# A change to a kernel

A Trainium2 kernel in raw Bass. Each change is traced through the code before it is run; then its result is given, and at the end why.

## The inputs

The reference program's inputs, by name, type and shape:

~~~text
x: float32 [64, 128, 512]
ctx_2048: float32 [64, 128, 512]
mask_BxS2_bk0: bool [64, 128]
L0_ffn_G: float32 [512, 8]
L0_ffn_gate_w: float32 [8, 64, 512]
L0_ffn_up_w: float32 [8, 64, 512]
L0_ffn_down_w: float32 [8, 512, 64]
L0_ffn_lora_A: float32 [8, 16, 512]
L0_ffn_lora_B: float32 [8, 512, 16]
~~~

## The kernel

This version passes the check below. Parts that the changes do not touch are left out, as marked.

~~~python
from contextlib import ExitStack
import numpy as np
import concourse.bass as bass
from concourse import mybir
F32 = mybir.dt.float32
F32R = mybir.dt.float32r
BF16 = mybir.dt.bfloat16
I32 = mybir.dt.int32
U32 = mybir.dt.uint32
U8 = mybir.dt.uint8
ALU = mybir.AluOpType
ACT = mybir.ActivationFunctionType
AX = mybir.AxisListType
B, S, D = 64, 128, 512
P = 128
KD = D // P
E, FE, R = 8, 64, 16
# ... lines 18 to 21 left out
TB = 4
NB = B // TB
# ... lines 24 to 29 left out
XW, SHIFT, RSTD, W1, ROW1, W2, ROW2, TOKEN = 520, 512, 513, 514, 515, 516, 517, 518
ZW = D + XW
NQ = TOK // P + EP - 1
GU = 2 * FE + R
WE = KD * GU
Q = FE // 2
KG = 3 * Q
assert 2 * R == Q
BA = 10
# ... lines 39 to 44 left out
EARLY_GROUPS = -(-KA // GB)
assert COVER <= NQ
GP = 32
SEG = 3 * E
SWEEP = B + 2
# ... lines 50 to 60 stand in the diff
CW = CT + KD * (S + E)
RO, RS = 9, 12
RI = RO + RS
IDENT, BEFORE, BASE, ROW0, LAST0, IOTA, NEXT, PART, SIGN, LOW, IDS, STRIPS, PACK = np.cumsum(
    [0, P, P, 2 * E, 2 * E, 2 * E, E, SEG, 1, 1, 1, TB, 2 * E]).tolist()
NCONST = PACK + len(GROUPS)
def xattn_moe(nc, x, cc, mask, wg, dn, dn_rest, g, consts, out):
    with ExitStack() as stack:
        def sb_of(held, name, shape, dt=F32):
            return held.enter_context(nc.sbuf_tensor(name, [P] + shape, dt))
        def sb(name, shape, dt=F32):
            return sb_of(stack, name, shape, dt)
        def sem(name):
            return stack.enter_context(nc.semaphore(name))
# ... lines 75 to 77 left out
        rd_ps = [stack.enter_context(nc.psum_tensor(f"rd{i}", [P, 1024], F32)) for i in range(2)]
        RD, RG = 256, 768
        xT_ps, sc_ps, pT_ps, rt_ps = bank0, bank1, bank2, bank3
        GMEAN, TABLES, OVER, PROD, STRIP = 128, (64, 256), 448, 0, 128
        hT_ps, gu_ps = (bank0, bank1), (bank2, rd_ps[0][:, 512:1024])
        gT_ps, y_ps = rd_ps[0][:, 0:512], (rd_ps[1][:, 0:512], rd_ps[1][:, 512:1024])
        wg_sb = sb("wg_sb", [E, WE])
        dn_a, dn_b = sb("dn_a", [E, WE], F32R), sb("dn_b", [E, WE], F32R)
        wg_flat, a_flat, b_flat = (w[:].rearrange("p e f -> p (e f)") for w in (wg_sb, dn_a, dn_b))
        g_sb, g_mean = sb("g_sb", [KD, E]), sb("g_mean", [E])
        g_strip, g_parts = sb("g_strip", [KD, GP]), sb("g_parts", [S])
        const_sb = sb("const_sb", [NCONST])
# ... lines 90 to 96 stand in the diff
        hT = sb("hT", [2, KD, P])
        avg = hT[:, 0, 0, :]
        th, gg = sb("th", [2, FE]), sb("gg", [2, KG])
        ggT_a, ggT_b = sb("ggT_a", [2, P], F32R), sb("ggT_b", [2, P], F32R)
        Z = 16
        counts, filled, n_blocks = sb("counts", [2, E], I32), sb("filled", [2, E], I32), sb("n_blocks", [2, E], I32)
        left_i, total127, filled128 = sb("left_i", [2, E], I32), sb("total127", [2, E]), sb("filled128", [2, E])
# ... lines 104 to 110 left out
        with ExitStack() as sweep:
# ... lines 112 to 114 left out
            mask_sb, any_sb = sb_of(sweep, "mask_sb", [S], U8), sb_of(sweep, "any_sb", [1])
            bias, valid = sb_of(sweep, "bias", [S + E], BF16), sb_of(sweep, "valid", [B])
# ... lines 117 to 132 left out
        def rows_of(q):
            slot = q % RI
            return z_own[:, slot, :] if slot < RO else z_shared[:, slot - RO, :]
        x1_rows = nc.dram_tensor("x1_rows", (ROWS, XW), F32).ap()
        z_rows = nc.dram_tensor("z_rows", (ROWS, ZW), F32).ap()
        x_loaded = [sem(f"x_loaded{i}") for i in range(RX)]
        cc_loaded = [sem(f"cc_loaded{i}") for i in range(RC)]
# ... lines 140 to 146 stand in the diff
        any_ready, valid_done, valid_ready, bias_ready = map(sem, ("any_ready", "valid_done", "valid_ready", "bias_ready"))
        masked_ready, prob_ready, rinv_ready = map(sem, ("masked_ready", "prob_ready", "rinv_ready"))
        pT_done, pT_ready, readout_done, x1_ready = map(sem, ("pT_done", "pT_ready", "readout_done", "x1_ready"))
        avg_set, mean_done, mean_ready, g_centred = map(sem, ("avg_set", "mean_done", "mean_ready", "g_centred"))
        strips_done, strips_ready, prod_done, prod_ready, part_ready = map(
            sem, ("strips_done", "strips_ready", "prod_done", "prod_ready", "part_ready"))
        after_set, dn_hi_set = sem("after_set"), sem("dn_hi_set")
        top_ready, which_ready, pair_ready, gap_step, turn_step, lexp_ready, hot_ready = map(
            sem, ("top_ready", "which_ready", "pair_ready", "gap_step", "turn_step", "lexp_ready", "hot_ready"))
        lsum_ready, linv_ready, count_done, place_ready, row_ready, token_ready, weight_ready = map(
            sem, ("lsum_ready", "linv_ready", "count_done", "place_ready", "row_ready", "token_ready", "weight_ready"))
        x1_scattered = [sem(f"x1_scattered{i}") for i in range(RE // TB)]
        total_done, tab_set, tab_step, table_ready, tabT_done, tabT_ready = map(
            sem, ("total_done", "tab_set", "tab_step", "table_ready", "tabT_done", "tabT_ready"))
        over_step, lanes_done, skip_ready = sem("over_step"), sem("lanes_done"), sem("skip_ready")
# ... lines 162 to 170 stand in the diff
        def down_rows(i):
            return slice(0, P) if i % 2 == 0 else slice(KG, P)
        def left(q, ring):
            return 16 * (q // ring)
# ... lines 175 to 181 left out
        def in_sweep(t, stage):
            return 0 <= t - stage < B
# ... lines 184 to 191 left out
        def _(sp):
            def load_x(n):
                if n >= RX:
                    sp.wait_ge(x1_ready, n - RX + 1)
                sp.dma_start(x_sb[:, n % RX, 0:D], x[n]).then_inc(x_loaded[n % RX], 16)
# ... lines 197 to 272 left out
        def _(pe):
            def turn_x(n):
                pe.wait_ge(xn_ready, n + 1)
                if n >= 1:
                    pe.wait_ge(xnT_ready, n)
                for k in range(KD):
                    mm = pe.transpose(xT_ps[:, k * P:(k + 1) * P], xn[:, n % 2, k * P:(k + 1) * P], ident)
                mm.then_inc(xT_done, 1)
# ... lines 281 to 283 left out
            def scores(n):
                pe.wait_ge(xnT_ready, n + 1)
                pe.wait_ge(cc_loaded[n % RC], 16 * (n // RC + 1))
                if n >= 1:
                    pe.wait_ge(masked_ready, n)
                    pe.wait_ge(part_ready, n)
                else:
                    pe.wait_ge(bias_ready, 2)
                    pe.wait_ge(before_ready, 1)
                pe.matmul(sc_ps[:, 0:S + E], tile_of[:, n:n + 1].broadcast_to([P, S]), bias[:], start=True, stop=False)
                for k in range(KD):
                    if k == KD // 2 and n >= 1:
                        turn_prob(n - 1)
                    mm = pe.matmul(sc_ps[:, 0:S + E], xnT[:, n % 2, k, :], by_feature(n, k, S + E), start=False, stop=(k == KD - 1))
                mm.then_inc(scores_done, 1)
            def strips_by_g(i):
                for n in (2 * i, 2 * i + 1):
                    pe.wait_ge(cc_loaded[n % RC], 16 * (n // RC + 1))
                if i == 0:
                    pe.wait_ge(g_centred, 2)
                else:
                    pe.wait_ge(x1_ready, 2 * i - 1)
                for k in range(0, KD, 2):
                    for j in range(4):
                        mm = pe.matmul(rd_ps[0][j * GP:(j + 1) * GP, STRIP:STRIP + S], g_strip[:, k + j % 2, :], by_feature(2 * i + j // 2, k + j % 2, S),
                                       start=(k == 0), stop=(k == KD - 2))
                mm.then_inc(strips_done, 1)
            def context_by_g(i):
                pe.wait_ge(strips_ready, i + 1)
                pe.matmul(rd_ps[0][:, PROD:PROD + 2 * E], g_parts[:], const_sb[:, STRIPS:STRIPS + 2 * E], start=True, stop=True).then_inc(prod_done, 1)
            def mean_g():
                pe.wait_ge(avg_set, 1)
                pe.wait_ge(g_loaded, 16)
                for k in range(KD):
                    mm = pe.matmul(pT_ps[:, GMEAN:GMEAN + E], avg, g_sb[:, k, :], start=(k == 0), stop=(k == KD - 1))
                mm.then_inc(mean_done, 1)
            def turn_prob(n):
                pe.wait_ge(prob_ready, n + 1)
                if n >= 1:
                    pe.wait_ge(pT_ready, n)
                pe.transpose(pT_ps[:, 0:S], prob[:, n % 2, :], ident).then_inc(pT_done, 1)
            def readout(n):
                pe.wait_ge(pT_ready, n + 1)
                pe.wait_ge(prod_ready, n // 2 + 1)
                if n >= 2:
                    pe.wait_ge(x1_ready, n - 1)
                pe.matmul(rd_ps[n % 2][:, RD:512], pT[:, n % 2, :], cc_sb[:, n % RC, 0:512 - RD], start=True, stop=True)
                pe.matmul(rd_ps[n % 2][:, 512:RG + E], pT[:, n % 2, :], cc_sb[:, n % RC, 512 - RD:CT], start=True, stop=True).then_inc(readout_done, 1)
            def add_rest(m):
                pe.wait_ge(place_ready, m + 1)
# ... lines 334 to 340 left out
            def rank(m):
                counted, chosen = rt_ps[:, 0:TB * 2 * E], hot[:, m % 2, :, :].rearrange("p b f -> p (b f)")
                pe.wait_ge(hot_ready, m + 1)
                if m == 0:
                    pe.wait_ge(before_ready, 3)
# ... lines 346 to 356 left out
            def total(m):
                add_rest(m - 1).then_inc(total_done, 1)
            def turn_table(i):
                (lo, hi), (first, last) = blocks_of(i), groups_of(i)
                pe.wait_ge(table_ready, 2 * i + 2)
                for k in range(4):
                    what = const_sb[:, PACK + first:PACK + last] if k < 2 else ident[:, lo:hi]
                    at = TABLES[i] + (k * (last - first) if k < 2 else 2 * (last - first) + (k - 2) * (hi - lo))
                    mm = pe.matmul(rt_ps[:, at:at + what.shape[1]], table[:, k:k + 1].broadcast_to([P, P]), what, start=False, stop=True, skip_group_check=True)
                mm.then_inc(tabT_done, 1)
# ... lines 367 to 400 stand in the diff
                else:
                    pe.wait_ge(row_loaded[q % RI], 16 * (q // RI + 1))
                if q >= 2:
                    pe.wait_ge(hT_ready, q - 1)
                for k in range(KD):
                    mm = pe.transpose(hT_ps[q % 2][:, k * P:(k + 1) * P], rows_of(q)[:, k * P:(k + 1) * P], ident)
                mm.then_inc(hT_done, 1)
            word = {}
            def expert_at(q):
                k, at = divmod(q, NQ)
                g = next(i for i, group in enumerate(GROUPS) if at in group)
                if q == 0:
                    pe.wait_ge(tabT_ready, 1)
                if q == KA:
                    pe.wait_ge(tabT_ready, 2)
# ... lines 416 to 421 stand in the diff
                    pe.wait_ge(gg_ready, q - 1)
                for k in range(KD):
                    mm = pe.matmul(gu_ps[q % 2][:, 0:GU], hT[:, q % 2, k, :], wg_flat[:, bass.ds(at + k * GU, GU)], start=(k == 0), stop=(k == KD - 1))
                mm.then_inc(gu_done, 1)
            def turn_gated(q):
                pe.wait_ge(gg_ready, q + 1)
                if q >= 1:
                    pe.wait_ge(lo_ready, q)
                pe.transpose(gT_ps[0:KG, 0:P], gg[:, q % 2, :], ident).then_inc(ggT_done, 1)
# ... lines 431 to 455 stand in the diff
                if gated is not None:
                    turn_gated(gated)
                if back is not None:
                    down(back, experts.pop(back))
                if t == RANKED:
                    rank(NB - 1)
                if t == SHARED:
# ... lines 463 to 465 left out
                if t == SKIP:
                    pe.wait_ge(over_step, 9)
                    pe.wait_ge(tabT_ready, 2)
                    pe.matmul(rt_ps[:, OVER:OVER + 2 * (COVER - KA)], ones[:], lanes[:].rearrange("p k q -> p (k q)"), start=False, stop=True, skip_group_check=True).then_inc(lanes_done, 1)
        @block.scalar
        def _(act):
            def keep_xT(n):
# ... lines 473 to 475 left out
                act.copy(xnT[:, n % 2, :, :], xT_ps[:].rearrange("p (k s) -> p k s", k=KD)).then_inc(xnT_ready, 1)
            def keep_pT(n):
# ... lines 478 to 480 left out
                act.activation(pT[:, n % 2, :], pT_ps[:, 0:S], ACT.Copy, scale=valid[:, n:n + 1]).then_inc(pT_ready, 1)
            def keep_strips(i):
# ... lines 483 to 485 left out
                act.copy(g_parts[:], rd_ps[0][:, STRIP:STRIP + S]).then_inc(strips_ready, 1)
            def keep_prod(i):
                slot = 2 * i % RC
                act.wait_ge(prod_done, i + 1)
                act.copy(cc_sb[:, slot:slot + 2, CG:CT], rd_ps[0][:, PROD:PROD + 2 * E].rearrange("p (n e) -> p n e", n=2)).then_inc(prod_ready, 1)
            def normalise_x(n):
# ... lines 492 to 498 left out
                act.activation(xn[:, n % 2, :], x_sb[:, n % RX, 0:D], ACT.Identity, scale=norm[:, m % 2, 0, b, 1:2],
                               bias=norm[:, m % 2, 0, b, 0:1]).then_inc(xn_ready, 1)
            def down_hi(i):
                act.wait_ge(dn_loaded, 16 * (i + 1))
                if i >= 2:
                    act.wait_ge(dn_ready, i - 1)
# ... lines 505 to 507 left out
                act.activation(dn_hi[own, i % 2, :].bitcast(F32R), dn_part(i)[own, :].bitcast(F32), ACT.Copy, scale=const_sb[own, SIGN:SIGN + 1]).then_inc(dn_hi_ready, 1)
            def down_same(i):
                act.wait_ge(dn_ready, i)
                act.copy(dn_part(i)[0:KG, :], dn_part(i - 1)[0:KG, :].bitcast(F32)).then_inc(dn_low_left, 1)
            def down_left(i):
                act.wait_ge(dn_hi_ready, i + 1)
                act.activation(dn_part(i).bitcast(F32), dn_part(i).bitcast(F32), ACT.Copy, scale=const_sb[:, LOW:LOW + 1]).then_inc(dn_low_left, 1)
            def softmax_exp(n):
# ... lines 516 to 519 left out
                act.activation(prob[:, n % 2, :], masked[:, n % 2, :], ACT.Exp, scale=-1.0, bias=rowmin[:, n % 2, :],
                               accum_out=rowsum[:, n % 2, :]).then_inc(prob_ready, 1)
            def keep_part(n):
                m, b = divmod(n, TB)
                act.wait_ge(scores_done, n + 1)
                act.activation(x_sb[:, n % RX, D:D + E], sc_ps[:, S:S + E], ACT.Copy, scale=std1[:, m % 2, b:b + 1]).then_inc(part_ready, 1)
            def router_exp(m):
# ... lines 527 to 532 stand in the diff
            act.wait_ge(const_loaded, 16)
            act.copy(tile_of[:], ident[:, 0:B]).then_inc(before_ready, 1)
            act.copy(before[:], const_sb[:, BEFORE:BEFORE + P]).then_inc(before_ready, 1)
            act.copy(base[:], const_sb[:, BASE:BASE + 2 * E]).then_inc(before_ready, 1)
            normalise_x(0)
            act.wait_ge(valid_done, 1)
            act.copy(valid[:], rt_ps[:, 0:B]).then_inc(valid_ready, 1)
            act.wait_ge(valid_ready, 1)
# ... lines 541 to 546 stand in the diff
                    keep_part(t - 1)
                if in_sweep(t, 2) and t % 2 == 0:
                    keep_prod((t - 2) // 2)
                if t + 2 in SUMS_AT:
                    down_hi(SUMS_AT.index(t + 2))
                if t in SUMS_AT:
                    i = SUMS_AT.index(t)
                    if i % 2 == 0:
                        down_left(i)
                    else:
                        down_same(i)
                if in_sweep(t, 0):
# ... lines 559 to 578 stand in the diff
                    act.wait_ge(t1_ready, q - 1)
                act.activation(th[:, q % 2, :], gu_ps[q % 2][:, 0:FE], ACT.Tanh, scale=0.5).then_inc(th_ready, 1)
            def gated_hi(q):
                act.wait_ge(ggT_done, q + 1)
# ... lines 583 to 595 stand in the diff
                if later is not None and later < NQ:
                    normalise(later)
                if t == SHARED - 1:
                    router_exp(NB - 1)
        @block.vector
        def _(dve):
            def early_stats(n):
# ... lines 603 to 605 left out
                dve.bn_stats(st1[:, n % 2, :], x_sb[:, n % RX, 0:D]).then_inc(st1_done, 1)
# ... lines 607 to 609 left out
            def stats_x(n):
# ... lines 611 to 614 left out
                dve.bn_stats(stats[:, (m - 1) % 2, 0, b, :], x_sb[:, n % RX, 0:D]).then_inc(x_stats, 1)
            def kinds(j):
                return slice(0 if j + 1 < NB else 1, 2)
            def moment_sums(j):
                of = stats[:, j % 2, kinds(j), :, :]
                if j + 1 < NB:
                    dve.wait_ge(x_stats, TB * j)
                dve.wait_ge(x1_stats, TB * j)
                if j == 1:
                    dve.wait_ge(early_step, 5 * len(early))
                else:
                    dve.wait_ge(norm_step, 3 * (j - 1))
                    dve.wait_ge(x_norm_ready, 2 * min(j - 1, NB - 2))
                dve.tensor_tensor(apart[:, kinds(j), :], of[:, :, :, 1], of[:, :, :, 4], ALU.subtract).then_inc(moment, 1)
                dve.tensor_tensor(means[:, kinds(j), :], of[:, :, :, 1], of[:, :, :, 4], ALU.add).then_inc(moment, 1)
                dve.tensor_tensor(sums[:, kinds(j), :], of[:, :, :, 2], of[:, :, :, 5], ALU.add).then_inc(moment, 1)
            def moment_square(j):
                dve.wait_ge(moment, MOMENTS * (j - 1) + 1)
                dve.scalar_tensor_tensor(out=apart[:, kinds(j), :], in0=apart[:, kinds(j), :], scalar=D / 4.0, in1=apart[:, kinds(j), :],
                                         op0=ALU.mult, op1=ALU.mult).then_inc(moment, 1)
            def moment_add(j):
                dve.wait_ge(moment, MOMENTS * (j - 1) + 4)
                dve.tensor_tensor(sums[:, kinds(j), :], sums[:, kinds(j), :], apart[:, kinds(j), :], ALU.add).then_inc(moment, 1)
            def moment_var(j):
                dve.wait_ge(moment, MOMENTS * (j - 1) + 5)
                dve.tensor_scalar(var[:, kinds(j), :], sums[:, kinds(j), :], 1.0 / D, EPS, ALU.mult, ALU.add).then_inc(moment, 1)
# ... lines 641 to 676 left out
            def stats_x1(n):
                m, b = divmod(n, TB)
                dve.wait_ge(x1_ready, n + 1)
                if m >= 2 and b == 0:
                    dve.wait_ge(moment, MOMENTS * (m - 1))
                dve.bn_stats(stats[:, (m + 1) % 2, 1, b, :], xe[:, n % RE, 0:D]).then_inc(x1_stats, 1)
# ... lines 683 to 691 left out
            def which_best(n):
                m, b = divmod(n, TB)
                dve.wait_ge(top_ready, n + 1)
                if m >= 2 and b == 0:
                    dve.wait_ge(pair_ready, m - 1)
                dve.max_index(which[:, m % 2, b, :], top[:, m % 2, b, :], xe[:, n % RE, D:D + E]).then_inc(which_ready, 1)
            def choose_pair(m):
                first, second = which[:, m % 2, :, 0], which[:, m % 2, :, 1]
                dve.wait_ge(which_ready, TB * m + TB)
                if m >= 1:
                    dve.wait_ge(turn_step, 2 * m)
                    dve.wait_ge(hot_ready, m)
                dve.tensor_tensor(pair[:, :, 0], first, second, ALU.min)
                dve.tensor_tensor(pair[:, :, 1], first, second, ALU.max)
                dve.tensor_tensor(turned[:], first, second, ALU.is_gt).then_inc(pair_ready, 1)
            def choose_hot(m):
                dve.wait_ge(pair_ready, m + 1)
                if m >= 2:
                    dve.wait_ge(count_done, m)
                dve.tensor_tensor(hot[:, m % 2, :, :].rearrange("p b (k e) -> p b k e", k=2),
                                  pair[:].rearrange("p b (k o) -> p b k o", o=1).broadcast_to([P, TB, 2, E]),
                                  const_sb[:, IOTA:IOTA + E].rearrange("p (b k e) -> p b k e", b=1, k=1).broadcast_to([P, TB, 2, E]),
                                  ALU.is_equal).then_inc(hot_ready, 1)
# ... lines 715 to 755 left out
            def early_scan():
                dve.wait_ge(tab_step, 2)
                dve.tensor_scalar(scan[0][:, :, Z:Z + E], filled[:], 1.0, None, ALU.mult).then_inc(tab_step, 1)
                dve.tensor_scalar(filled128[:], filled[:], -float(P), None, ALU.mult).then_inc(tab_step, 1)
# ... lines 760 to 768 left out
            def late_count():
                dve.wait_ge(tab_step, 19)
                dve.tensor_scalar(n_left[:], n_blocks[:], 1.0, None, ALU.mult).then_inc(tab_step, 1)
# ... lines 772 to 782 left out
            def keep_skip():
                dve.wait_ge(lanes_done, 1)
                dve.tensor_scalar(skip[:].rearrange("p k q -> p (k q)"), rt_ps[:, OVER:OVER + 2 * (COVER - KA)], q_here, float(ROWS),
                                  ALU.is_gt, ALU.mult).then_inc(skip_ready, 1)
            def keep_table(i):
# ... lines 788 to 790 left out
                dve.tensor_copy(packed[KEPT:KEPT + 1, :, first:last], rt_ps[KEPT:KEPT + 1, TABLES[i]:at].rearrange("p (k g) -> p k g", k=2))
                dve.tensor_copy(first_row[KEPT:KEPT + 1, :, lo:hi],
                                rt_ps[KEPT:KEPT + 1, at:at + 2 * (hi - lo)].rearrange("p (k q) -> p k q", k=2)).then_inc(tabT_ready, 1)
            dve.memset(zeros[:], 0.0)
            dve.memset(g_strip[:, :, E:GP], 0.0).then_inc(g_centred, 1)
            dve.memset(scan[0][:], 0.0).then_inc(tab_set, 1)
# ... lines 797 to 802 stand in the diff
            early_mean(1)
            mask_rows()
            for n in (2, 3):
                early_stats(n)
                early_mean(n)
            for t in range(SWEEP):
# ... lines 809 to 863 left out
                if t == 1:
                    dve.wait_ge(tab_set, 4)
                    dve.wait_ge(const_loaded, 16)
                    dve.tensor_copy(starts[:, :, 0:E], per_pass(ROW0, E)).then_inc(tab_set, 1)
                if in_sweep(t, 2):
                    best(t - 2)
                if t % TB == 2 and t // TB + 1 in range(2, NB):
                    x_norm(t // TB + 1)
                if in_sweep(t, 8) and (t - 8) % TB == 0:
# ... lines 873 to 886 stand in the diff
                return rows.rearrange("p (i c) -> p i c", c=Q)
            def gated(q):
                j = q % 2
                dve.wait_ge(th_ready, q + 1)
                if q >= 2:
                    dve.wait_ge(gg_ready, q - 1)
                dve.scalar_tensor_tensor(out=halves(t1[:, j, :])[:, 0:3:2, :], in0=halves(th[:, j, :]), scalar=1.0, in1=halves(gu_ps[j][:, 0:FE]),
                                         op0=ALU.add, op1=ALU.mult).then_inc(t1_ready, 1)
                dve.wait_ge(t1_ready, q + 1)
                if q >= 2:
# ... lines 897 to 910 stand in the diff
                dve.wait_ge(y_done, q + 1)
                if KA <= at < COVER:
                    dve.wait_ge(skip_ready, 1)
                    place_at = row[:, to:to + 1].bitcast(I32)
# ... lines 915 to 924 stand in the diff
                    gated_again(part)
                if back is not None:
                    add_expert(back)
                if t == RANKED + 1:
                    locate_place(NB - 1)
                    locate_row(NB - 1)
# ... lines 931 to 951 left out
        def _(pool):
            def early_norms(i):
# ... lines 954 to 959 left out
                pool.tensor_scalar(neg[:, 0, b], mv[:, m, b, 0], -1.0, None, ALU.mult).then_inc(early_step, 1)
                pool.wait_ge(early_step, done + 2)
                pool.tensor_tensor(norm[:, m, 0, b, 1], var[:, 0, b], nhalf[:, 0, b], ALU.pow).then_inc(early_step, 1)
# ... lines 963 to 969 left out
            def norms(m):
# ... lines 971 to 975 left out
                pool.tensor_scalar(neg[:, 1, :], means[:, 1, :], -0.5, None, ALU.mult).then_inc(norm_step, 1)
                pool.tensor_tensor(xe[:, own, RSTD], var[:, 1, :], nhalf[:, 1, :], ALU.pow).then_inc(norm_step, 1)
                pool.wait_ge(norm_step, 3 * m + 2)
                pool.tensor_tensor(xe[:, own, SHIFT], neg[:, 1, :], xe[:, own, RSTD], ALU.mult).then_inc(norm_step, 1)
            def number(m):
                own = slice(TB * m % RE, TB * m % RE + TB)
                pool.tensor_scalar(xe[:, own, TOKEN].bitcast(I32), const_sb[:, IDS:IDS + TB], float(TB * P * m), None, ALU.add).then_inc(token_ready, 1)
            def gaps(m):
# ... lines 984 to 988 left out
                pool.tensor_tensor(lexp[:, :, 0:E], mine, mine[:, :, 0:1].broadcast_to([P, TB, E]), ALU.subtract).then_inc(gap_step, 1)
                pool.wait_ge(gap_step, 2 * m + 1)
                pool.tensor_tensor(lexp[:, :, 0:E], lexp[:, :, 0:E], xe[:, own, RSTD:RSTD + 1].broadcast_to([P, TB, E]), ALU.mult).then_inc(gap_step, 1)
            def rows_at(row, at):
                return bass.IndirectOffsetOnAxis(ap=row[:, at:at + 1].bitcast(I32), axis=0)
            def turn_gaps(m):
                pool.wait_ge(gap_step, 2 * m + 2)
                pool.wait_ge(pair_ready, m + 1)
                pool.tensor_tensor(lexp[:, :, E], lexp[:, :, 1], turned[:], ALU.mult).then_inc(turn_step, 1)
                pool.wait_ge(turn_step, 2 * m + 1)
                pool.tensor_tensor(lexp[:, :, E + 1], lexp[:, :, 1], lexp[:, :, E], ALU.subtract).then_inc(turn_step, 1)
            def scatter_x1(n):
                m, row = n // TB, xe[:, n % RE, :]
                pool.wait_ge(row_ready, m + 1)
                pool.wait_ge(norm_step, 3 * m + 3)
                pool.wait_ge(token_ready, m + 1)
                pool.wait_ge(weight_ready, m + 1)
                pool.indirect_dma_start(out=x1_rows[:, :], out_offset=rows_at(row, ROW1), in_=row, in_offset=None,
                                        bounds_check=ROWS - 1, oob_is_err=False).then_inc(x1_scattered[m % (RE // TB)], 16)
            def down_parts(i):
# ... lines 1009 to 1014 stand in the diff
                if q < NQ:
                    pool.indirect_dma_start(out=z_rows[:, :], out_offset=rows_at(row, D + ROW2), in_=row, in_offset=None,
                                            bounds_check=ROWS - 1, oob_is_err=False).then_inc(row_left[q % RI], 16)
                else:
                    pool.indirect_dma_start(out=out[:, :], out_offset=rows_at(row, D + TOKEN), in_=row[:, D:2 * D], in_offset=None,
                                            bounds_check=TOK - 1, oob_is_err=False).then_inc(row_left[q % RI], 16)
# ... lines 1021 to 1027 left out
            def early_past():
                pool.wait_ge(tab_step, 7)
                pool.tensor_scalar(past[:, :, 0:E], scan[1][:, :, Z:Z + E], q_here, None, ALU.is_le).then_inc(tab_step, 1)
                pool.tensor_scalar(row_at[:, :, 0:E + 1], scan[1][:, :, Z - 1:Z + E], q_here, -float(P), ALU.subtract, ALU.mult).then_inc(tab_step, 1)
            def early_rows():
                pool.wait_ge(tab_step, 9)
                pool.tensor_tensor(row_at[:, :, 0:E + 1], row_at[:, :, 0:E + 1], starts[:, :, 0:E + 1], ALU.add).then_inc(tab_step, 1)
                pool.tensor_tensor(picked[:, :, 0:E], past[:, :, 0:E], const_sb[:, NEXT:NEXT + E].rearrange("p (k e) -> p k e", k=1).broadcast_to([P, 2, E]),
                                   ALU.mult).then_inc(tab_step, 1)
            def early_jump():
# ... lines 1038 to 1040 left out
                pool.tensor_tensor(jump[:, :, 0:E], jump[:, :, 0:E], past[:, :, 0:E], ALU.mult).then_inc(tab_step, 1)
            def early_table():
                pool.wait_ge(tab_step, 15)
                pool.tensor_tensor(jumps[:], jumps[:], row_at[:, :, 0], ALU.add).then_inc(tab_step, 1)
                pool.tensor_scalar(table[:, 0:2], expert[:], 1.0, None, ALU.mult).then_inc(table_ready, 1)
                pool.wait_ge(tab_step, 16)
                pool.tensor_scalar(table[:, 2:4], jumps[:], float(NOWHERE), None, ALU.min).then_inc(table_ready, 1)
            def late_one():
                pool.wait_ge(tab_step, 20)
                pool.tensor_scalar(scan[0][:, :, one], filled128[:], -1.0 / P, None, ALU.mult).then_inc(tab_step, 1)
# ... lines 1051 to 1069 left out
            def late_past():
                pool.wait_ge(tab_step, 33)
                pool.tensor_scalar(past[:], scan[1][:, :, Z:Z + SEG], q_here, None, ALU.is_le).then_inc(tab_step, 1)
                pool.tensor_scalar(row_at[:], scan[1][:, :, Z - 1:Z + SEG], q_here, -float(P), ALU.subtract, ALU.mult).then_inc(tab_step, 1)
            def late_rows():
                pool.wait_ge(tab_step, 35)
                pool.tensor_tensor(row_at[:], row_at[:], starts[:], ALU.add).then_inc(tab_step, 1)
                pool.tensor_tensor(picked[:], past[:], const_sb[:, NEXT:NEXT + SEG].rearrange("p (k e) -> p k e", k=1).broadcast_to([P, 2, SEG]),
                                   ALU.mult).then_inc(tab_step, 1)
            def late_jump():
# ... lines 1080 to 1082 left out
                pool.tensor_tensor(jump[:], jump[:], past[:], ALU.mult).then_inc(tab_step, 1)
            def late_table():
                pool.wait_ge(tab_step, 41)
                pool.tensor_tensor(jumps[:], jumps[:], row_at[:, :, 0], ALU.add).then_inc(tab_step, 1)
                pool.tensor_scalar(table[:, 0:2], expert[:], 1.0, None, ALU.mult).then_inc(table_ready, 1)
# ... lines 1088 to 1092 left out
            def overlap_jump():
# ... lines 1094 to 1096 left out
                pool.tensor_tensor(jump[:], jump[:], past[:], ALU.mult).then_inc(over_step, 1)
# ... lines 1098 to 1102 left out
                pool.tensor_scalar(over[:], over[:], 0.0, float(P), ALU.max, ALU.min).then_inc(over_step, 1)
            def overlap_lanes():
                pool.wait_ge(over_step, 7)
                for k in range(2):
# ... lines 1107 to 1115 stand in the diff
            pool.wait_ge(pad_set, 1)
            pool.wait_ge(const_loaded, 16)
            pool.tensor_scalar(after[:], const_sb[:, BEFORE:BEFORE + P], -1.0, 1.0, ALU.mult, ALU.add).then_inc(after_set, 1)
            pool.tensor_scalar(pad[:, D + ROW2:D + TOKEN + 1].bitcast(I32), const_sb[:, PART:PART + 1].broadcast_to([P, 2]), float(ROWS), None, ALU.add).then_inc(pad_set, 1)
            for t in range(SWEEP):
                if in_sweep(t, 10):
                    pool.wait_ge(x1_ready, min(t - 2, B))
                    scatter_x1(t - 10)
                if in_sweep(t, 9) and (t - 9) % TB == 0:
                    number((t - 9) // TB)
                if t % TB == 2 and t // TB + 1 in range(2, NB):
                    x_scale(t // TB + 1)
                if in_sweep(t, 6) and (t - 6) % TB == 0:
                    norms((t - 6) // TB)
# ... lines 1130 to 1137 stand in the diff
                if t == TALLY + 3:
                    early_step_of(1)
                if t == TALLY + 4:
                    early_step_of(2)
                    early_past()
                if t == TALLY + 5:
                    early_rows()
# ... lines 1145 to 1160 stand in the diff
                if q == COUNTED + 2:
                    late_others()
                if q == COUNTED + 3:
                    late_starts()
                if q == COUNTED + 4:
# ... lines 1166 to 1189 left out
def kernel(x, ctx_2048, mask_BxS2_bk0, L0_ffn_G, L0_ffn_gate_w, L0_ffn_up_w, L0_ffn_down_w, L0_ffn_lora_A, L0_ffn_lora_B):
# ... lines 1191 to 1199 left out
    into = np.concatenate([gate, up[:, :Q], lora_a, up[:, Q:]], 1)
    into = into.transpose(2, 0, 1).reshape(KD, P, E, GU).transpose(1, 2, 0, 3).reshape(P, E, KD * GU)
# ... lines 1202 to 1229 left out
~~~

## The check

Each version is built for the chip and then run in the instruction-level simulator with its race detector on. The run must end, and the outputs must be finite and agree with the reference within bounds. A version can fail by a data race, a semaphore race, a deadlock, NaN or inf, wrong values, a read of memory that it has not written, or a refusal by the build. The simulator fills memory that was never written with NaN and refuses most reads of bytes that still belong to an earlier tile. The race detector takes semaphore waits and drains, with what follows from them, as order. Queue order serves between TensorE's matmuls and transposes, except in the row-tile case below; on another engine it does not order a compute instruction's write after an earlier compute instruction's read, whatever the distance. It also counts as data races, when nothing orders them, two engines on one PSUM bank and 32-partition quadrant, reads included; two matmuls from different row tiles of one tiling mode into one bank and quadrant; and two Pool instructions in which different Q7 cores both read or both write the same 16 partitions, the cores being counted from each operand's start partition. A wait on an engine's compute instruction covers its earlier compute instructions. Most reads of SBUF or PSUM bytes last written under another tensor's name are refused, padding included.

## Change 1, to the kernel above

~~~diff
--- before.py
+++ after.py
@@ -50,11 +50,14 @@
 WARM = 44, 12
 SUMS_AT = sorted([*range(TB * 2 + 3, B, TB), TB * 4, TB * 5])
 assert len(SUMS_AT) == 2 * E
+ADDED_AT = [t + 1 for t in SUMS_AT]
+ROWS_AT = [2, 5, 18, 22]
+RESTS_AT = [2, 3, 4, 5, 6, 7, 18, 22, 23]
 PADDED_AT = [6, 7, 8, 8, 9, 9, 10, 11]
 assert len(PADDED_AT) == E
 TICKS = 2 * NQ + 3
 TALLY, EARLY_TABLE = TB * BA + 4, TB * BA + 14
-RANKED, SHARED, COUNTED, SUMMED, TABLE, OVERLAP, SKIP = 1, 5, 7, 21, 25, 26, 30
+RANKED, SHARED, COUNTED, SUMMED, TABLE, OVERLAP, SKIP = 2, 5, 7, 21, 25, 26, 30
 RX, RC, RE = 11, 6, 16
 assert RC % 2 == 0
 CG, CT = D, D + E
@@ -90,7 +93,7 @@
         ident = const_sb[:, IDENT:IDENT + P]
         before, after, ones, tile_of = sb("before", [P], BF16), sb("after", [P], BF16), sb("ones", [P], BF16), sb("tile_of", [B], BF16)
         base = sb("base", [2 * E], BF16)
-        nhalf = sb("nhalf", [2, TB])
+        nhalf, pause = sb("nhalf", [2, TB]), sb("pause", [2, 2])
         pad, zeros = sb("pad", [ZW]), sb("zeros", [S])
         t1 = sb("t1", [2, KG])
         z_own = sb("z_own", [RO, ZW])
@@ -140,7 +143,7 @@
         const_loaded, g_loaded, wg_loaded, dn_loaded, dn_hi_ready, dn_low_left, dn_ready = map(
             sem, ("const_loaded", "g_loaded", "wg_loaded", "dn_loaded", "dn_hi_ready", "dn_low_left", "dn_ready"))
         mask_loaded = sem("mask_loaded")
-        set_up, ones_set, pad_set, before_ready = sem("set_up"), sem("ones_set"), sem("pad_set"), sem("before_ready")
+        rested, set_up, ones_set, pad_set, before_ready = sem("rested"), sem("set_up"), sem("ones_set"), sem("pad_set"), sem("before_ready")
         st1_done, mv1_ready, early_step, norm_step, xn_ready = map(sem, ("st1_done", "mv1_ready", "early_step", "norm_step", "xn_ready"))
         x_stats, x1_stats, moment, x_scale_ready, x_norm_ready = map(sem, ("x_stats", "x1_stats", "moment", "x_scale_ready", "x_norm_ready"))
         xT_done, xnT_ready, scores_done = map(sem, ("xT_done", "xnT_ready", "scores_done"))
@@ -162,9 +165,9 @@
         padded = [sem(f"padded{k}") for k in range(2)]
         row_loaded = [sem(f"row_loaded{i}") for i in range(RI)]
         row_left = [sem(f"row_left{i}") for i in range(RI)]
-        h_ready, hT_done, hT_ready, gu_done, th_ready, t1_ready, gg_ready, ggT_done, hi_ready, lo_ready, again, y_done, z_ready = map(
+        h_ready, hT_done, hT_ready, gu_done, th_ready, t1_ready, gg_ready, ggT_done, hi_ready, lo_ready, again_hi, again_lo, y_done, z_ready = map(
             sem, ("h_ready", "hT_done", "hT_ready", "gu_done", "th_ready", "t1_ready", "gg_ready", "ggT_done", "hi_ready", "lo_ready",
-                  "again", "y_done", "z_ready"))
+                  "again_hi", "again_lo", "y_done", "z_ready"))
         MOMENTS = 6
         def dn_part(i):
             return (dn_a, dn_b)[i % 2][:, i // 2, 0:D]
@@ -367,34 +370,6 @@
             def warm_up(n):
                 for _ in range(n):
                     pe.matmul(rd_ps[1][:, 512:512 + P], ones[:], ones[:], start=True, stop=True)
-            pe.wait_ge(ones_set, 1)
-            warm_up(WARM[0])
-            pe.wait_ge(const_loaded, 16)
-            pe.wait_ge(any_ready, 1)
-            pe.matmul(rt_ps[:, 0:B], any_sb[0:B, :].broadcast_to([B, P]), ident[0:B, 0:B], start=True, stop=True).then_inc(valid_done, 1)
-            warm_up(WARM[1])
-            for t in range(SWEEP):
-                if in_sweep(t, 1):
-                    scores(t - 1)
-                if t == 1:
-                    mean_g()
-                if t == B + 1:
-                    turn_prob(B - 1)
-                if in_sweep(t, 2) and t % 2 == 0:
-                    context_by_g((t - 2) // 2)
-                if in_sweep(t, 0):
-                    turn_x(t)
-                if in_sweep(t, 2):
-                    readout(t - 2)
-                if in_sweep(t, 1) and t % 2 == 1:
-                    strips_by_g((t - 1) // 2)
-                if in_sweep(t, 7) and (t - 7) % TB == 0:
-                    rank((t - 7) // TB)
-                if t == TALLY:
-                    total(BA)
-                if t == EARLY_TABLE:
-                    pe.wait_ge(place_ready, BA + 2)
-                    turn_table(0)
             def turn_h(q):
                 if q < NQ:
                     pe.wait_ge(h_ready, q + 1)
@@ -416,6 +391,37 @@
                 if at == GROUPS[g].start:
                     word[0] = pe.value_load(packed[KEPT:KEPT + 1, k, g:g + 1], min_val=0, max_val=(1 << EB * GB) - 1)
                 return pe.snap(word[0] // (1 << EB * (at - GROUPS[g].start)) % (1 << EB) * WE, min_val=0, max_val=(E - 1) * WE)
+            pe.wait_ge(ones_set, 1)
+            warm_up(WARM[0])
+            pe.wait_ge(const_loaded, 16)
+            pe.wait_ge(any_ready, 1)
+            pe.matmul(rt_ps[:, 0:B], any_sb[0:B, :].broadcast_to([B, P]), ident[0:B, 0:B], start=True, stop=True).then_inc(valid_done, 1)
+            warm_up(WARM[1])
+            for t in range(SWEEP):
+                if in_sweep(t, 1):
+                    scores(t - 1)
+                if t == 1:
+                    mean_g()
+                if t == B + 1:
+                    turn_prob(B - 1)
+                if in_sweep(t, 2) and t % 2 == 0:
+                    context_by_g((t - 2) // 2)
+                if in_sweep(t, 0):
+                    turn_x(t)
+                if t == B:
+                    experts = {0: expert_at(0)}
+                    turn_h(0)
+                if in_sweep(t, 2):
+                    readout(t - 2)
+                if in_sweep(t, 1) and t % 2 == 1:
+                    strips_by_g((t - 1) // 2)
+                if in_sweep(t, 7) and (t - 7) % TB == 0:
+                    rank((t - 7) // TB)
+                if t == TALLY:
+                    total(BA)
+                if t == EARLY_TABLE:
+                    pe.wait_ge(place_ready, BA + 2)
+                    turn_table(0)
             def gate_up(q, at):
                 pe.wait_ge(hT_ready, q + 1)
                 if q >= 2:
@@ -431,25 +437,26 @@
             def down(q, at):
                 j = q % 2
                 pe.wait_ge(lo_ready, q + 1)
-                pe.wait_ge(again, q + 1)
+                pe.wait_ge(again_hi, q + 1)
+                pe.wait_ge(again_lo, q + 1)
                 if q >= 2:
                     pe.wait_ge(z_ready, q - 1)
                 pe.matmul(y_ps[j][:], ggT_a[:, j, :], a_flat[:, bass.ds(at, D)], start=True, stop=False)
                 pe.matmul(y_ps[j][:], ggT_b[:, j, :], b_flat[:, bass.ds(at, D)], start=False, stop=True).then_inc(y_done, 1)
             pe.wait_ge(wg_loaded, 16 * E)
-            pe.wait_ge(dn_ready, 2 * E)
-            experts = {0: expert_at(0)}
             for t in range(TICKS):
                 turn, into, gated, back = (in_tick(t, i) for i in range(4))
-                if t == 1:
-                    pe.wait_ge(part_ready, B)
                 if t == 2:
                     pe.wait_ge(x1_ready, B - 1)
                 if t == 3:
                     pe.wait_ge(x1_ready, B)
-                if turn is not None:
+                    pe.wait_ge(dn_ready, 2 * E)
+                if t == 1:
+                    gate_up(into, experts[into])
+                    pe.wait_ge(part_ready, B)
+                if turn is not None and t >= 1:
                     turn_h(turn)
-                if into is not None:
+                if into is not None and t != 1:
                     gate_up(into, experts[into])
                 if t + 1 < 2 * NQ:
                     experts[t + 1] = expert_at(t + 1)
@@ -527,6 +534,16 @@
                 act.wait_ge(gap_step, 2 * m + 2)
                 act.wait_ge(turn_step, 2 * m + 2)
                 act.activation(lexp[:], lexp[:], ACT.Exp).then_inc(lexp_ready, 1)
+            def normalise(q):
+                row = rows_of(q)
+                act.wait_ge(row_loaded[q % RI], 16 * (q // RI + 1))
+                act.activation(row[:, 0:D], row[:, D:2 * D], ACT.Identity, scale=row[:, D + RSTD:D + RSTD + 1],
+                               bias=row[:, D + SHIFT:D + SHIFT + 1]).then_inc(h_ready, 1)
+            def keep_hT(q):
+                act.wait_ge(hT_done, q + 1)
+                if q >= 2:
+                    act.wait_ge(gu_done, q - 1)
+                act.copy(hT[:, q % 2, :, :], hT_ps[q % 2][:].rearrange("p (k s) -> p k s", k=KD)).then_inc(hT_ready, 1)
             act.dma_start(mask_sb[0:B, :], mask).then_inc(mask_loaded, 16)
             act.dma_start(const_sb[:], consts).then_inc(const_loaded, 16)
             act.dma_start(g_sb[:], g).then_inc(g_loaded, 16)
@@ -541,6 +558,8 @@
             for t in range(SWEEP):
                 if in_sweep(t, 2) and t % 2 == 0:
                     keep_strips((t - 2) // 2)
+                if t == B:
+                    normalise(0)
                 if in_sweep(t, 2):
                     keep_pT(t - 2)
                 if in_sweep(t, 1):
@@ -559,20 +578,12 @@
                     keep_xT(t)
                 if in_sweep(t, 1):
                     softmax_exp(t - 1)
+                if t == B:
+                    keep_hT(0)
                 if in_sweep(t, -1):
                     normalise_x(t + 1)
                 if in_sweep(t, 8) and (t - 8) % TB == 0:
                     router_exp((t - 8) // TB)
-            def normalise(q):
-                row = rows_of(q)
-                act.wait_ge(row_loaded[q % RI], 16 * (q // RI + 1))
-                act.activation(row[:, 0:D], row[:, D:2 * D], ACT.Identity, scale=row[:, D + RSTD:D + RSTD + 1],
-                               bias=row[:, D + SHIFT:D + SHIFT + 1]).then_inc(h_ready, 1)
-            def keep_hT(q):
-                act.wait_ge(hT_done, q + 1)
-                if q >= 2:
-                    act.wait_ge(gu_done, q - 1)
-                act.copy(hT[:, q % 2, :, :], hT_ps[q % 2][:].rearrange("p (k s) -> p k s", k=KD)).then_inc(hT_ready, 1)
             def half_tanh(q):
                 act.wait_ge(gu_done, q + 1)
                 if q >= 2:
@@ -583,13 +594,16 @@
                 if q >= 2:
                     act.wait_ge(y_done, q - 1)
                 act.copy(ggT_a[0:KG, q % 2, :], gT_ps[0:KG, 0:P]).then_inc(hi_ready, 1)
-            normalise(0)
+                act.wait_ge(hi_ready, q + 1)
+                act.copy(ggT_a[KG:P, q % 2, :], ggT_a[0:Q, q % 2, :].bitcast(F32)).then_inc(again_hi, 1)
             normalise(1)
             for t in range(TICKS):
                 turn, into, gated, later = (in_tick(t, i) for i in (0, 1, 2, -2))
-                if turn is not None:
+                if t == 1:
+                    half_tanh(into)
+                if turn is not None and t >= 1:
                     keep_hT(turn)
-                if into is not None:
+                if into is not None and t != 1:
                     half_tanh(into)
                 if gated is not None:
                     gated_hi(gated)
@@ -797,6 +811,7 @@
             dve.memset(scan[1][:], 0.0).then_inc(tab_set, 1)
             dve.memset(starts[:], float(NOWHERE)).then_inc(tab_set, 1)
             dve.memset(bounds[:], 0.0).then_inc(tab_set, 1)
+            dve.memset(t1[:, :, Q:2 * Q], 2.0)
             early_stats(0)
             early_mean(0)
             early_stats(1)
@@ -873,14 +888,6 @@
                     weigh_sum((t - 8) // TB)
                 if t == EARLY_TABLE:
                     keep_table(0)
-            which_best(B - 1)
-            stats_x1(B - 1)
-            choose_pair(NB - 1)
-            moment_sums(NB)
-            choose_hot(NB - 1)
-            moment_square(NB)
-            moment_add(NB)
-            moment_var(NB)
             def twice(rows):
                 return bass.AP(tensor=rows.tensor, offset=rows.offset, ap=[list(rows.ap[0]), [Q, 2], [1, Q + R]])
             def halves(rows):
@@ -897,14 +904,22 @@
                     dve.wait_ge(ggT_done, q - 1)
                 dve.tensor_tensor(gg[:, j, :].rearrange("p (i c) -> p i c", i=2), t1[:, j, :].rearrange("p (i c) -> p i c", i=2),
                                   twice(gu_ps[j][:, FE:GU]), ALU.mult).then_inc(gg_ready, 1)
+            gated(0)
+            which_best(B - 1)
+            stats_x1(B - 1)
+            choose_pair(NB - 1)
+            moment_sums(NB)
+            choose_hot(NB - 1)
+            moment_square(NB)
+            moment_add(NB)
+            moment_var(NB)
             def gated_lo(q):
                 dve.wait_ge(hi_ready, q + 1)
                 if q >= 2:
                     dve.wait_ge(y_done, q - 1)
                 dve.tensor_tensor(ggT_b[0:KG, q % 2, :], gT_ps[0:KG, 0:P], ggT_a[0:KG, q % 2, :].bitcast(F32), ALU.subtract).then_inc(lo_ready, 1)
             def gated_again(q):
-                dve.tensor_copy(ggT_a[KG:P, q % 2, :], ggT_a[0:Q, q % 2, :].bitcast(F32))
-                dve.tensor_copy(ggT_b[KG:P, q % 2, :], ggT_a[2 * Q:KG, q % 2, :].bitcast(F32)).then_inc(again, 1)
+                dve.tensor_copy(ggT_b[KG:P, q % 2, :], ggT_a[2 * Q:KG, q % 2, :].bitcast(F32)).then_inc(again_lo, 1)
             def add_expert(q):
                 (k, at), row = divmod(q, NQ), rows_of(q)
                 weight, to = D + (W1, W2)[k], D + (ROW2, TOKEN)[k]
@@ -915,10 +930,9 @@
                     dve.tensor_tensor(place_at, place_at, skip[:, k, at - KA:at - KA + 1], ALU.add)
                 dve.scalar_tensor_tensor(out=row[:, D:2 * D], in0=y_ps[q % 2][:], scalar=row[:, weight:weight + 1], in1=row[:, D:2 * D],
                                          op0=ALU.mult, op1=ALU.add).then_inc(z_ready, 1)
-            dve.memset(t1[:, :, Q:2 * Q], 2.0)
             for t in range(TICKS):
                 into, part, back = (in_tick(t, i) for i in (1, 2, 3))
-                if into is not None:
+                if into is not None and t >= 2:
                     gated(into)
                 if part is not None:
                     gated_lo(part)
@@ -1009,6 +1023,12 @@
                 pool.wait_ge(dn_low_left, i + 1)
                 pool.wait_ge(dn_hi_ready, i + 1)
                 pool.tensor_tensor(dn_part(i), dn_part(i).bitcast(F32), dn_hi[:, i % 2, :], ALU.add).then_inc(dn_ready, 1)
+            def rest(i):
+                if i >= 1:
+                    pool.wait_ge(rested, 2 * i)
+                pool.tensor_tensor(pause[:, 1, :], pause[:, 0, :], pause[:, 0, :], ALU.mult).then_inc(rested, 1)
+                pool.wait_ge(rested, 2 * i + 1)
+                pool.tensor_tensor(pause[:, 0, :], pause[:, 1, :], pause[:, 1, :], ALU.mult).then_inc(rested, 1)
             def scatter_block(q):
                 row = rows_of(q)
                 pool.wait_ge(z_ready, q + 1)
@@ -1107,9 +1127,10 @@
                     pool.tensor_scalar(lanes[:, k, :], ident[:, KA:COVER], over[:, k:k + 1], None, ALU.mult).then_inc(over_step, 1)
             pool.memset(ones[:], 1.0).then_inc(ones_set, 1)
             pool.memset(nhalf[:], -0.5).then_inc(set_up, 1)
+            pool.memset(pause[:], 1.0).then_inc(set_up, 1)
             pool.memset(avg, 1.0 / D).then_inc(avg_set, 1)
             pool.memset(pad[:], 0.0).then_inc(pad_set, 1)
-            pool.wait_ge(set_up, 1)
+            pool.wait_ge(set_up, 2)
             for i in range(len(early)):
                 early_norms(i)
             pool.memset(dn_hi[:, 1, :], 0.0).then_inc(dn_hi_set, 1)
@@ -1130,8 +1151,8 @@
                 if in_sweep(t, 7) and (t - 7) % TB == 0:
                     gaps((t - 7) // TB)
                     turn_gaps((t - 7) // TB)
-                if t in SUMS_AT:
-                    down_parts(SUMS_AT.index(t))
+                if t in ADDED_AT:
+                    down_parts(ADDED_AT.index(t))
                 if t == TALLY + 2:
                     pool.wait_ge(tab_set, 5)
                     early_step_of(0)
@@ -1145,16 +1166,24 @@
                     early_jump()
                 if t == TALLY + 8:
                     early_table()
-            for n in range(SWEEP - 10, B - TB):
-                scatter_x1(n)
+            rests = iter(range(2 * len(RESTS_AT) + TB))
+            last = range(SWEEP - 10, B - TB)
+            scatter_x1(last[0])
+            rest(next(rests))
+            scatter_x1(last[1])
             norms(NB - 1)
             number(NB - 1)
+            scatter_x1(last[2])
             gaps(NB - 1)
+            scatter_x1(last[3])
             turn_gaps(NB - 1)
             for q in range(2 * NQ):
                 scatter_block(q)
-                if q % 3 == 2 and q // 3 in range(TB):
-                    scatter_x1(B - TB + q // 3)
+                if q in RESTS_AT:
+                    rest(next(rests))
+                if q in ROWS_AT:
+                    scatter_x1(B - TB + ROWS_AT.index(q))
+                    rest(next(rests))
                 if q == COUNTED + 1:
                     late_one()
                     late_two()
~~~

### Trace

1. Hunks in order.
- Constants: `ADDED_AT`, `ROWS_AT`, `RESTS_AT` are new; `RANKED` goes 1→2.
- New SBUF `pause` [P,2,2]; new semaphores `rested`, `again_hi`, `again_lo` (replacing `again`).
- PE: `expert_at(0)` and `turn_h(0)` move into sweep t==B (bank0, `hT_done`).
- PE ticks: `dn_ready` wait moves to t==3; at t==1 `gate_up(0)` precedes the `part_ready` wait and `turn_h(1)`.
- ACT: `normalise(0)` and `keep_hT(0)` move to t==B; `half_tanh(0)` precedes `keep_hT(1)`; `gated_hi` also copies `ggT_a[KG:P]`.
- DVE: `t1` memset is early; `gated(0)` precedes `which_best(B - 1)`; `gated_again` keeps only the `ggT_b` copy.
- Pool: `rest`, second `set_up` increment, `down_parts` one turn later, tail scatters re-spaced.

2. `down_parts`. `SUMS_AT` is 11, 15, 16, 19, 20, 23, …, 59, 63, so 16 distinct values; `ADDED_AT` is 12, 16, 17, 20, 21, 24, …, 60, 64, all below `SWEEP` = 66. ACT `down_hi(i)` at SUMS−2 waits `dn_ready, i - 1`. For i=2, t=14 needs parts(0) at 12. For i=3, t=17 needs parts(1) at 16. For i=4, t=18 needs parts(2) at 17. `down_same(i)` waits `dn_ready, i`: i=3 at t=19 needs parts(2) at 17; i=15 at t=63 needs parts(14) at 60. Parts(15) at Pool t=64 needs ACT t=63. No cycle appears.

3. Does `down` still have its weights? `back` first exists at t=3, and `pe.wait_ge(dn_ready, 2 * E)` stands at t==3 before it. `gate_up` uses `wg_flat`, covered by `pe.wait_ge(wg_loaded, 16 * E)`. Closed.

4. Is bank0 free for `turn_h(0)`? It was `xT_ps`. The last `turn_x(63)` is at t=63, and ACT's read of it gives `xnT_ready` 64. At t=64 `scores(63)` comes first with `pe.wait_ge(xnT_ready, n + 1)` = 64. No later `turn_x` exists. Closed by that wait.

5. `hT[:, 0]` also holds `avg`, read by `mean_g` at t=1. ACT's `keep_hT(0)` waits `hT_done` 1, an increment of a later PE instruction, which covers the earlier matmuls. Closed.

6. Can PE, ACT and DVE lock at t=64? PE: `scores(63)` needs `masked_ready` 63, `part_ready` 63 and, in `turn_prob(62)`, `prob_ready` 63; the two ACT increments come from ACT t=63. `context_by_g(31)` needs `strips_ready` 32, from `keep_strips(31)`, which ACT issues before `normalise(0)`. Then `turn_h(0)` needs `h_ready` 1 from `normalise(0)`.
ACT next does `keep_pT(62)` (PE `turn_prob(62)`, earlier), `keep_part(63)`, `keep_prod(31)`, `softmax_exp(63)`, and only then `keep_hT(0)`. Should DVE put x1 of tile 62 ahead of masking, it needs `readout(62)`, which PE issues after `turn_h(0)`; its `pT_ready` 63 comes before `softmax_exp`. `router_exp(14)` follows `keep_hT(0)`, which waits on PE's already satisfied `turn_h(0)`. No cycle on printed lines.

7. `normalise(0)` needs `row_loaded[0]`. The SP load is left out, so its exact wait is not checked. What is printed fits: `turn_table(0)` runs at t=54, `keep_table(0)` also at 54, and slot 0 is in `z_own`, since `q % RI < RO`. `expert_at(0)` waits `tabT_ready` 1, produced ten turns before t=64. Scatter of tile 43 is at Pool t=53, needing only `x1_ready` 51. This is residual risk, not a fault.

8. Tick start. PE t=0: only `expert_at(1)`. PE t=1: `gate_up(0)` writes bank2, formerly `pT_ps`. ACT's last read gives `pT_ready` 64, waited by `readout(63)` at t=65. The mean column's reader precedes `g_centred` 2, if as named; PE waited it in `strips_by_g(0)`. Then `part_ready` 64 precedes `turn_h(1)` into bank1. The masked read of bank1 is behind `prob_ready` 64, waited in `turn_prob(63)`. Closed.

9. `gated(0)` on DVE blocks `choose_hot(15)` until `th_ready` 1. The chain is `hT_ready` 1 → `gate_up(0)` at t=1 → ACT `half_tanh(0)` at t=1. ACT does `normalise(1)` and `normalise(2)` first, needing rows 1 and 2, again own slots. None of the printed steps needs `pair_ready` 16 or `hot_ready` 16 first. PE waits `hot_ready` 16 in `rank(15)` at t==2, after `turn_gated(0)`. DVE `locate_place(15)` moves with it to t=3, and `gated_lo(0)` at t=2 needs nothing later. Closed.

10. `t1` memset columns 32..63 with `t1[:, :, Q:2 * Q]`; `gated` writes thirds 0 and 2 of 96, disjoint. The multiply reading all of `t1` sits behind `dve.wait_ge(t1_ready, q + 1)`, which covers the older memset. DVE's `into` is skipped at t=1 and resumes with `gated(1)` at t=2, so nothing runs twice.

11. `ggT_a` duplicate on ACT: 32 partitions from 0:32 to 96:128, output F32R, input bitcast F32. The read follows `act.wait_ge(hi_ready, q + 1)`. Overwriting q−2's copy follows `y_done, q - 1`. PE waits both `again_hi` and `again_lo`. DVE's read of `ggT_a[64:96]` is ordered by `hi_ready` in `gated_lo`; ACT's next overwrite waits the `y_done` of a `down` that waited `again_lo`. `ggT_b[KG:P]` is covered by `gated_lo`'s `y_done` wait. Closed.

12. `rest`: `pause` is filled before `pool.wait_ge(set_up, 2)`. Each call waits `2 * i` and `2 * i + 1`, so both the read-after-write and the write-after-read have waits. All operands start at partition 0, so core k keeps its own partitions. Calls number 1+9+4 = 14, against an iterator of 22. `pause` holds 16 bytes per partition; a total cannot be formed from what is printed. Two more semaphores count against the 256 on the core, of which some are reserved.

13. Pool tail. `last` is 56..59, all four scattered. `norms(15)` needs moments issued after `gated(0)`; nothing in that chain waits for tiles 57..59. Its slots are 12..15, while 58 and 59 use 10 and 11. `gaps`/`turn_gaps(15)` still precede the block loop, so `router_exp(15)` at ACT t=4 is served.

14. Tiles 62 and 63 now scatter after blocks 18 and 22 instead of 8 and 11. Could a row load need them sooner? `expert_at` takes the late table at `KA`, and `turn_table(1)` belongs to `TABLE` = 25, with `SKIP` = 30 still using it, so early blocks reach past 22. Blocks up to there need only early tiles. Rows 9..20 alias `z_shared`: 12·1032·4 = 49,536 bytes. `x_sb` (11·520·4 = 22,880) and a six-slot `cc_sb` of width 1064 (25,536 if F32) nearly fill that, so `xe` need not lie there. The releasing SP waits are left out. No printed line closes a cycle.

15. Weighing: banks, duplicates, waits and counts close. The riskiest new access is `turn_h(0)` in bank0, closed by `xnT_ready` 64; the remaining doubt is the unseen row loads for steps 7 and 14. The forecast is a pass.

Verdict before the run: it passes the check (chance of passing: 76 in 100).

### Result

The version passed the check. It also gave the right result on a Trainium2 chip.

## Why change 1 passed

A near version deadlocked:

~~~text
DeadlockException: Deadlock detected!
simulate(): machine quiescent with 8 timeline(s) still parked — deadlock:
  Core 0: PL is stuck at I-19814 (EventSemaphore, just before kernel.py:1020): token_ready (Sem177) is 15 and must be >= 16. Everything found on this core that adds to it has run; PL I-19746 (TensorScalarPtr, kernel.py:996) is the last in program order.
  Core 0: DVE is stuck at I-17337 (TensorReduce, kernel.py:788): tab_step (Sem185) is 20 and must be >= 39. PL I-19878 (TensorScalarPtr, kernel.py:1070) would add 1, but comes 33 instructions after I-19814, where PL is stuck; 21 more instructions would add to it.
[cut]
~~~

From that version to this one:

~~~diff
--- before.py
+++ after.py
@@ -1173,4 +1173,5 @@
             scatter_x1(last[1])
             norms(NB - 1)
+            number(NB - 1)
             scatter_x1(last[2])
             gaps(NB - 1)
~~~

The near version broke in Pool's tail. In the sweep, `if in_sweep(t, 9) and (t - 9) % TB == 0:` runs `number` for t = 9, 13, …, 65, hence m = 0..14, giving 15 increments of `token_ready`. The scatters of 56..59 have m = 14 and need only 15. Tile 60 has m = 15, so after block 2 `pool.wait_ge(token_ready, m + 1)` needs 16. The tail's `number(NB - 1)` supplies that increment, and it stands before the block loop on the same queue.

The near version lacks exactly this line. Its message shows PL stuck at `token_ready` 15 >= 16 with every known adder already run. The parked scatter is likely tile 60's, since m = 15 follows from the 16. DVE's park on `tab_step` is a consequence: PL I-19878 would add to it but lies 33 instructions behind I-19814.

The rule comes from the code and the message: a wait ends only if enough increments can run before it, and Pool cannot pass its own blocked instruction. Several other moves hold by printed waits, such as `xnT_ready` 64 in `scores(63)` before `turn_h(0)` reuses bank0.

The trace in hindsight. The forecast was right, on steps 4, 6, 8 and 9 for the early first block, but no step counted `token_ready`, the risk that the near version shows. Step 7 is false: "needing only `x1_ready` 51". `scatter_x1(43)`, with m = 10, also waits `row_ready` 11, `norm_step` 33, `token_ready` 11 and `weight_ready` 11. Step 13 counted scatters and slots correctly but passed over `number(NB - 1)`. Steps 7 and 14 rested on left-out SP loads and on `KA`; step 13's claim about the chain to `norms(15)` rested on left-out waits. The pass settles these doubts for the simulated run, and the chip gave the right result too.

To carry over. When a queue's tail is re-spaced after a loop, recount each semaphore that its moved waits need: loop increments plus tail increments, all standing before the wait if the same queue supplies them.
